# A change to a kernel

A Trainium2 kernel in raw Bass. Each change is traced through the code before it is run; then its result is given, and at the end why.

## The inputs

From the reference program:

~~~python
kernel_name = 'mk_conv_seq_d2_conv_nchw512_r4_c5bf84'
~~~

The reference program's inputs, by name, type and shape:

~~~text
x: float32 [8, 128, 32, 32]
L0_conv_ln1_g: float32 [128]
L0_conv_ln1_b: float32 [128]
L0_conv_in_w: float32 [384, 128]
L0_conv_in_b: float32 [384]
L0_conv_out_w: float32 [128, 128]
L0_conv_out_b: float32 [128]
L0_conv_ln2_g: float32 [128]
L0_conv_ln2_b: float32 [128]
L0_conv_fc1_w: float32 [256, 128]
L0_conv_fc1_b: float32 [256]
L0_conv_fc2_w: float32 [128, 256]
L0_conv_fc2_b: float32 [128]
L1_conv_wq: float32 [64, 128]
L1_conv_bq: float32 [64]
L1_conv_wk: float32 [64, 128]
L1_conv_bk: float32 [64]
L1_conv_wv: float32 [64, 128]
L1_conv_bv: float32 [64]
L1_conv_wo: float32 [128, 64]
L1_conv_bo: float32 [128]
~~~

## The kernel

This version passes the check below. Parts that the changes do not touch are left out, as marked.

~~~python
from contextlib import ExitStack
import concourse.bass as bass
from concourse import mybir
F32 = mybir.dt.float32
F32R = mybir.dt.float32r
BF16 = mybir.dt.bfloat16
ACT = mybir.ActivationFunctionType
ALU = mybir.AluOpType
AXIS_X = mybir.AxisListType.X
IMAGES, C, SIDE = 8, 128, 32
WIN = 8
KEYS = WIN * WIN
TOKENS = SIDE * SIDE
HALF = TOKENS // 2
WH = HALF // KEYS
PAIRS = WH // 2
HEADS, DH = 8, 16
QUADS = 4
HIDDEN = 256
E = 64
EPS = 1e-5
SCORE_SCALE = DH ** -0.5
VB = DH + 1
Q_, K_, O_, F1_, F2_ = 0, 1, 2, 3, 5
class Loop:
    def __init__(self, eng, i):
        self.eng, self.i, self.kept = eng, i, {}
    def number(self, a, b):
        if isinstance(self.i, int):
            return a * self.i + b
        if (a, b) not in self.kept:
            self.kept[a, b] = self.eng.snap(self.i * a + b)
        return self.kept[a, b]
    def half(self, c):
        return Half(self, c)
    def halves(self, c):
        both = self.number(2, 2 * c + 2)
        return both + 1 if isinstance(self.i, int) and self.i + c == IMAGES - 1 else both
    def image(self, c, times=1):
        return self.number(times, times * (c + 1))
    def follows(self, c):
        return not isinstance(self.i, int) or self.i + c >= 0
class Half:
    tiles, cols, early = range(4), slice(0, HALF), False
    def __init__(self, loop, c):
        self.loop, self.c, self.par = loop, c, c % 2
    def n(self, back=0, times=1, less=0):
        return self.loop.number(2 * times, times * (self.c - back + 1) - less)
    def of_parity(self, back=0, times=1):
        return self.loop.number(times, times * ((self.c - back) // 2 + 1))
    def follows(self, back):
        return not isinstance(self.loop.i, int) or 2 * self.loop.i + self.c - back >= 0
    def first_image(self):
        return not self.follows(2)
    def second(self):
        return self.follows(1) and not self.follows(2)
class Part(Half):
    def __init__(self, loop, part):
        super().__init__(loop, 1)
        self.part, self.early = part, part == 0
        self.tiles, self.cols = range(2 * part, 2 * part + 2), slice(part * HALF // 2, (part + 1) * HALF // 2)
    def n(self, back=0, times=1, less=0):
        return times * (2 * IMAGES - back + (0 if back else self.part))
def build(nc, x, ln1_g, ln1_b, in_w, in_b, out_w, out_b, ln2_g, ln2_b, fc1_w, fc1_b, fc2_w, fc2_b,
          wq, bq, wk, bk, wv, bv, wo, bo, out):
    ctx = ExitStack()
    with ctx:
        def sb(name, shape, dt=F32):
            return ctx.enter_context(nc.sbuf_tensor(name, shape, dt))
        def sem(name):
            return ctx.enter_context(nc.semaphore(name))
        def sems(name, n):
            return [sem(f"{name}{k}") for k in range(n)]
        in_w_rows = sb("in_w_rows", [128, 3, C])
        out_w_rows = sb("out_w_rows", [128, C])
# ... lines 76 to 91 left out
        head_a = sb("head_a", [128, 2])
        ident = sb("ident", [128, 128])
        neg_ident = sb("neg_ident", [128, 128], BF16)
        minus_half = sb("minus_half", [128, 4])
        table_sink = sb("table_sink", [128, 3])
# ... lines 97 to 102 left out
        xn_tok = sb("xn_tok", [128, 4, C])
        xn = sb("xn", [C, HALF])
        xn_h = sb("xn_h", [C, HALF], F32R)
        xn_l = sb("xn_l", [C, HALF], F32R)
        q_h = sb("q_h", [C, HALF], F32R)
        q_l = sb("q_l", [C, HALF], F32R)
        k_h = sb("k_h", [C, HALF], F32R)
        k_l = sb("k_l", [C, HALF], F32R)
        v_tok = sb("v_tok", [128, PAIRS, C])
        qd_h = sb("qd_h", [C, 2, QUADS, HALF], F32R)
        qd_l = sb("qd_l", [C, 2, QUADS, HALF], F32R)
        kd_h = sb("kd_h", [C, 2, WH, 2, KEYS], F32R)
        kd_l = sb("kd_l", [C, 2, WH, 2, KEYS], F32R)
        vd = sb("vd", [128, 2, WH, 2, VB, QUADS])
        row_max = sb("row_max", [128, 2, HEADS])
        max_wide = sb("max_wide", [128, 2, HEADS, KEYS], BF16)
        probs = sb("probs", [128, 2, 2, QUADS, KEYS])
        inv_sum = sb("inv_sum", [128, HEADS])
        o_tok = sb("o_tok", [128, PAIRS, C])
        o_h = sb("o_h", [C, HALF], F32R)
        o_l = sb("o_l", [C, HALF], F32R)
        y1 = sb("y1", [C, 2, HALF])
        stats2 = sb("stats2", [128, 4, 6])
        mv2 = sb("mv2", [128, 4, 2])
        rstd2 = sb("rstd2", [128, 4])
        yn_tok = sb("yn_tok", [128, 4, C])
        yn_h = sb("yn_h", [C, HALF], F32R)
        yn_l = sb("yn_l", [C, HALF], F32R)
        hid = sb("hid", [128, 2, HALF])
        hid_h = sb("hid_h", [128, 2, HALF], F32R)
        hid_l = sb("hid_l", [128, 2, HALF], F32R)
        y2 = sb("y2", [C, HALF])
        y2_h = sb("y2_h", [C, 2, HALF], F32R)
        y2_l = sb("y2_l", [C, 2, HALF], F32R)
        kv_tok = sb("kv_tok", [128, 2, 4, 2 * E])
        kvT = sb("kvT", [2 * E, E])
        bT = sb("bT", [E, C])
        mT = sb("mT", [C, C])
        m_h = sb("m_h", [C, C], F32R)
        m_l = sb("m_l", [C, C], F32R)
        d_col = sb("d_col", [C, 1])
        out_sb = sb("out_sb", [C, 2, HALF])
        def bank(name):
            return ctx.enter_context(nc.psum_tensor(name, [128, 512], F32))
        p_score = bank("p_score")
        p_scoreT = bank("p_scoreT")
        p_attn = bank("p_attn")
        p_a = [bank("p_a0"), bank("p_a1")]
        p_c = [bank("p_c0"), bank("p_c1")]
        p_d = bank("p_d")
        qkv_w_dma, w_dma, w_late_dma = sem("qkv_w_dma"), sem("w_dma"), sem("w_late_dma")
        ident_set, const_ready = sem("ident_set"), sem("const_ready")
        q_zero_set, v_const_set = sems("q_zero_set", 2), sem("v_const_set")
        wT_ready, wT_kept, bias_ready, bias_kept = sem("wT_ready"), sem("wT_kept"), sem("bias_ready"), sem("bias_kept")
        ob_kept, w_scaled, w_high, w_ready = sem("ob_kept"), sem("w_scaled"), sem("w_high"), sem("w_ready")
        x_dma, x_first_dma = sems("x_dma", 2), sems("x_first_dma", 2)
        x_res_set = sem("x_res_set")
        xT_ready, ln1_stats, ln1_mv, ln1_var, ln1_rstd, xn_tok_set = (
            sem("xT_ready"), sem("ln1_stats"), sem("ln1_mv"), sem("ln1_var"), sem("ln1_rstd"), sem("xn_tok_set"))
        xnT_ready, xn_high, xn_low, xn_full = sem("xnT_ready"), sem("xn_high"), sem("xn_low"), sem("xn_full")
        q_ready, q_high, q_low, k_ready, k_high, k_low = (
            sem("q_ready"), sem("q_high"), sem("q_low"), sem("k_ready"), sem("k_high"), sem("k_low"))
        v_ready, v_kept = sem("v_ready"), sem("v_kept")
        q_high_dma, q_low_dma, v_dma = sem("q_high_dma"), sem("q_low_dma"), sem("v_dma")
        first_q_high_dma, first_q_low_dma = sems("first_q_high_dma", 2), sem("first_q_low_dma")
        kd_high, kd_low = sems("kd_high", 2), sems("kd_low", 2)
        score_ready, max_ready, max_wide_ready = sems("score_ready", 4), sems("max_ready", 4), sems("max_wide_ready", 4)
        scoreT_ready, probs_ready = sems("scoreT_ready", 4), sems("probs_ready", 4)
        attn_ready, inv_ready, o_tok_ready = sems("attn_ready", 4), sems("inv_ready", 4), sems("o_tok_ready", 4)
        oT_ready, o_high, o_low, proj_ready, y1_ready = (
            sem("oT_ready"), sem("o_high"), sem("o_low"), sem("proj_ready"), sem("y1_ready"))
        yT_ready, ln2_stats, ln2_mv, ln2_var, ln2_rstd, yn_tok_set = (
            sem("yT_ready"), sem("ln2_stats"), sem("ln2_mv"), sem("ln2_var"), sem("ln2_rstd"), sem("yn_tok_set"))
        ynT_ready, yn_high, yn_low = sem("ynT_ready"), sem("yn_high"), sem("yn_low")
        fc1_ready, hid_high, hid_full, hid_low = sems("fc1_ready", 2), sems("hid_high", 2), sems("hid_full", 2), sems("hid_low", 2)
        fc2_ready, y2_ready, y2_high, y2_low = sem("fc2_ready"), sem("y2_ready"), sem("y2_high"), sem("y2_low")
        kv_ready, kv_kept = sem("kv_ready"), sem("kv_kept")
        kvT_ready, kvT_kept, bT_ready, bT_kept = sem("kvT_ready"), sem("kvT_kept"), sem("bT_ready"), sem("bT_kept")
        mT_ready, mT_kept, m_high, m_low, d_kept = sem("mT_ready"), sem("mT_kept"), sem("m_high"), sem("m_low"), sem("d_kept")
        fin_ready, fin_kept = sems("fin_ready", 2), sems("fin_kept", 2)
        out_dma = sems("out_dma", 2)
        exp_table, silu_table = sem("exp_table"), sem("silu_table")
        pool_waits, pe_waits, dve_waits = sem("pool_waits"), sem("pe_waits"), sem("dve_waits")
        Q_HIGH_ELSEWHERE, Q_LOW_ELSEWHERE = 2, 1
        QKV_W_LOADS, W_LOADS, W_LATE_LOADS = 4, 12, 5
        def col(k, n=1, rows=128):
            return cols[0:rows, k:k + n]
        def in_windows(half, v):
            return half.rearrange("p (v win row c) -> p v win row c", v=2, win=4, row=WIN)[:, v]
        def in_rows(half, v):
            return half.rearrange("p (v row win c) -> p v win row c", v=2, row=WIN, win=4)[:, v]
        def c_banks(h):
            return p_a if h.early else p_c
        def x_of(h):
            return (x_first if h.first_image() else x_in)[:, h.par, :]
        def x_landed(h):
            return (x_first_dma[h.par], 16) if h.first_image() else (x_dma[h.par], h.of_parity(2, times=16))
        def norm_banks(h):
            return p_c if h.second() else p_a
        def images(eng, prologue, step_even, step_odd, epilogue):
            prologue(Loop(eng, 0))
            first, last = Loop(eng, 0), Loop(eng, IMAGES - 1)
            step_even(first, more=True, c=False)
            step_odd(first, more=True, d=False)
            with eng.Fori(1, IMAGES - 1) as i:
                body = Loop(eng, i)
                step_even(body, more=True, c=True)
                step_odd(body, more=True, d=True)
            step_even(last, more=False, c=True)
            step_odd(last, more=False, d=True)
            epilogue(last)
        block = ctx.enter_context(nc.Block())
        @block.sync
        def _(sp):
            def load(dst, src, done=w_dma):
                sp.dma_start(dst, src).then_inc(done, 16)
            def column(v, n=1):
                return v.rearrange("(n p) -> p n", n=n)
# ... lines 221 to 273 left out
                sp.wait_ge(q_low, h.n())
                for j in range(QUADS):
                    head_pair = slice(32 * j, 32 * j + 32)
                    sp.dma_start(qd_l[head_pair, h.par, j, :].bitcast(F32), q_l[head_pair, :].bitcast(F32)
                                 ).then_inc(q_low_dma, 16)
            def spread_v(h):
                sp.wait_ge(v_kept, h.n())
                if h.follows(2):
                    sp.wait_ge(attn_ready[PAIRS - 1], h.n(2))
                slot = vd[:, h.par].rearrange("row (p win) a d j -> row p win a (d j)", win=2)
                for a in range(2):
                    for win in range(2):
                        sp.dma_start(slot[64 * a:64 * a + 64, :, win, a, 0:KEYS],
                                     v_tok[64 * win:64 * win + 64, :, 64 * a:64 * a + 64]).then_inc(v_dma, 16)
            def store(loop, c):
                for half in range(2):
                    dst = out.rearrange("b c (h row) win -> b h c (row win)", h=2)[loop.number(1, c), half]
                    sp.wait_ge(fin_kept[half], loop.image(c))
                    sp.dma_start(dst, out_sb[:, half, :]).then_inc(out_dma[half], 16)
            def prologue(loop):
                load_x(loop.half(2))
                sp.wait_ge(q_zero_set[0], 2)
                spread_first_q(loop.half(0))
                sp.wait_ge(v_const_set, 5)
                spread_v(loop.half(0))
                load_late()
                sp.wait_ge(q_zero_set[1], 2)
            def step_even(loop, more, c):
                if more and c:
                    load_x(loop.half(2))
                spread_q(loop.half(1))
                spread_v(loop.half(1))
            def step_odd(loop, more, d):
                if more:
                    load_x(loop.half(3))
                    spread_q(loop.half(2))
                    spread_v(loop.half(2))
                if d:
                    store(loop, -1)
            def epilogue(loop):
                store(loop, 0)
                for half in range(2):
                    sp.wait_ge(out_dma[half], 16 * IMAGES)
            images(sp, prologue, step_even, step_odd, epilogue)
        @block.gpsimd
        def _(pool):
            pool.memset(ident[:], 0.0).then_inc(ident_set, 1)
            pool.wait_ge(ident_set, 1)
            pool.affine_select(out=ident[:], in_=ident[:], compare_op=ALU.not_equal, fill=1.0, base=0,
                               pattern=[[-1, 128]], channel_multiplier=1).then_inc(ident_set, 1)
            pool.wait_ge(ident_set, 2)
            pool.tensor_scalar(neg_ident[:], ident[:], -1.0, None, ALU.mult).then_inc(const_ready, 1)
            pool.memset(minus_half[:], -0.5).then_inc(const_ready, 1)
            pool.memset(vd[:], 0.0).then_inc(v_const_set, 1)
            pool.wait_ge(v_const_set, 1)
            def set_sum_columns(s):
                for a in range(2):
                    pool.memset(vd[64 * a:64 * a + 64, s, :, a, DH, :], 1.0).then_inc(v_const_set, 1)
            def waited():
                pool.sem_inc(pool_waits, 1)
            def residual(h):
                pool.wait_ge(*x_landed(h))
                if h.follows(2):
                    pool.wait_ge(y1_ready, h.n(2))
                waited()
                for v in range(2):
                    last = pool.tensor_scalar(in_windows(x_res[:, h.par, :], v), in_rows(x_of(h), v),
                                              out_b2[:, 0:1], None, ALU.add)
                last.then_inc(x_res_set, 1)
            def rstd(h, mv, mv_set, var_set, out_, out_set, read):
                pool.wait_ge(mv_set, h.n())
                if h.follows(1):
                    pool.wait_ge(read, h.n(1))
                waited()
                tiles = slice(h.tiles[0], h.tiles[-1] + 1)
                pool.tensor_scalar(out_[:, tiles], mv[:, tiles, 1], EPS, None, ALU.add).then_inc(var_set, 1)
                pool.wait_ge(var_set, h.n())
                pool.tensor_tensor(out_[:, tiles], out_[:, tiles], minus_half[:, tiles], ALU.pow).then_inc(out_set, 1)
            def k_low_block(h):
                if h.follows(2):
                    pool.wait_ge(scoreT_ready[PAIRS - 1], h.n(2))
                pool.wait_ge(k_low, h.n())
                waited()
                pool.tensor_scalar(kd_l[:, h.par, :, 0, :], k_l[:].bitcast(F32).rearrange("p (win k) -> p win k", k=KEYS),
                                   head_a[:, 0:1], None, ALU.mult).then_inc(kd_low[0], 1)
            def hidden_low(h, t):
                pool.wait_ge(hid_high[t], h.n())
                pool.wait_ge(hid_full[t], h.n())
                if h.follows(1):
                    pool.wait_ge(fc2_ready, h.n(1))
                pool.tensor_tensor(hid_l[:, t], hid[:, t], hid_h[:, t].bitcast(F32), ALU.subtract
                                   ).then_inc(hid_low[t], 1)
            def y2_low_part(h):
                pool.wait_ge(y2_high, h.n())
                pool.tensor_tensor(y2_l[:, h.par, h.cols], y2[:, h.cols], y2_h[:, h.par, h.cols].bitcast(F32), ALU.subtract
                                   ).then_inc(y2_low, 1)
            def rstd1_of(h):
                rstd(h, mv1, ln1_mv, ln1_var, rstd1, ln1_rstd, xn_tok_set)
            def rstd2_of(h):
                rstd(h, mv2, ln2_mv, ln2_var, rstd2, ln2_rstd, yn_tok_set)
            def qkv_weights_low():
                pool.wait_ge(w_high, 1)
                pool.tensor_tensor(wl[:, 0:2], w_full[:, 0:2], wh[:, 0:2].bitcast(F32), ALU.subtract).then_inc(w_ready, 1)
            def weights_low():
                pool.wait_ge(w_high, 2)
                pool.tensor_tensor(wl[:, 2:7], w_full[:, 2:7], wh[:, 2:7].bitcast(F32), ALU.subtract).then_inc(w_ready, 1)
# ... lines 380 to 390 left out
            def prologue(loop):
                rstd1_of(loop.half(0))
                qkv_weights_low()
                pool.wait_ge(w_ready, 1)
                set_sum_columns(0)
                set_sum_columns(1)
                pool.wait_ge(v_const_set, 5)
                rstd1_of(loop.half(1))
                spread_first_q(loop.half(0))
                pool.memset(qd_h[:, 1].bitcast(F32), 0.0).then_inc(q_zero_set[1], 1)
                pool.memset(qd_l[:, 1].bitcast(F32), 0.0).then_inc(q_zero_set[1], 1)
            def step(loop, b, with_a, with_next, with_c, with_tail, with_last=False):
                a, next_a, c, tail = loop.half(b.c + 1), loop.half(b.c + 2), loop.half(b.c - 1), loop.half(b.c - 2)
                if with_tail:
                    y2_low_part(tail)
                if with_c:
                    rstd2_of(c)
                if with_c and not with_tail:
                    residual(b)
                if with_a and with_c:
                    residual(a)
                if with_a:
                    k_low_block(a)
                if with_next:
                    rstd1_of(next_a)
                if not with_c:
                    weights_low()
                    pool.wait_ge(ob_kept, 1)
                    residual(b)
                if with_c:
                    hidden_low(c, 0)
                if with_last:
                    rstd2_of(Part(loop, 0))
                if with_c:
                    hidden_low(c, 1)
            def step_even(loop, more, c):
                step(loop, loop.half(0), True, more, c, c)
            def step_odd(loop, more, d):
                step(loop, loop.half(1), more, more, True, d, not more)
            def epilogue(loop):
                early, late = Part(loop, 0), Part(loop, 1)
                rstd2_of(late)
                y2_low_part(loop.half(0))
                y2_low_part(early)
                y2_low_part(late)
            images(pool, prologue, step_even, step_odd, epilogue)
        @block.tensor
        def _(pe):
            def three_passes(dst, blocks, moving):
                passes = [(weight, moving_part) for (b_h, b_l), (m_h, m_l) in zip(blocks, moving)
                          for weight, moving_part in ((b_h, m_h), (b_h, m_l), (b_l, m_h))]
                for k, (weight, moving_part) in enumerate(passes):
                    last = pe.matmul(dst, weight, moving_part, start=k == 0, stop=k == len(passes) - 1)
                return last
            def weights(b):
                return wh[:, b, :], wl[:, b, :]
            def load_qkv_weights(other):
                pe.wait_ge(qkv_w_dma, 16 * QKV_W_LOADS)
                for k in range(3):
                    last = pe.transpose(p_score[:, C * k:C * k + C], in_w_rows[:, k, :], ident[:])
                last.then_inc(wT_ready, 1)
                a_transpose(other)
                pe.wait_ge(wT_kept, 1)
                for k in range(3):
                    last = pe.matmul(p_d[:, k:k + 1], wT[:, k, :], col(B1), start=True, stop=True)
                last.then_inc(bias_ready, 1)
            def load_weights():
                pe.wait_ge(w_dma, 16 * W_LOADS)
                pe.wait_ge(xn_tok_set, 2)
                pe.wait_ge(xn_full, 2)
                blocks = [out_w_rows[:]] + [fc1_rows[:, k, :] for k in range(2)] + \
                         [fc2_rows[:, 0:C], fc2_rows[:, C:2 * C]] + [kv_rows[:]]
                for k, weight in enumerate(blocks):
                    pe.transpose(p_c[k // 4][:, C * (k % 4):C * (k % 4) + C], weight, ident[:])
                pe.transpose(p_c[1][:, 2 * C:3 * C], wo_rows[:], ident[:]).then_inc(wT_ready, 1)
            def load_biases():
                pe.wait_ge(wT_kept, 2)
                pe.wait_ge(bias_kept, 1)
                for k in range(2):
                    pe.matmul(p_d[:, 3 + k:4 + k], wT[:, 4 + k, :], col(B2), start=True, stop=True)
                pe.matmul(p_d[:, 8:9], wT[:, 3, :], qkv_b[:, 2:3], start=True, stop=True).then_inc(bias_ready, 1)
            def a_transpose(h):
                pe.wait_ge(*x_landed(h))
                if h.follows(2):
                    pe.wait_ge(v_kept, h.n(1))
                for t in range(4):
                    last = pe.transpose(norm_banks(h)[0][:, C * t:C * t + C], x_of(h)[:, C * t:C * t + C], ident[:])
                last.then_inc(xT_ready, 1)
            def a_back(h):
                pe.wait_ge(xn_tok_set, h.n())
                if h.follows(2):
                    pe.wait_ge(k_high, h.n(1))
                if h.follows(2):
                    pe.wait_ge(k_low, h.n(1))
                for t in range(4):
                    last = pe.transpose(norm_banks(h)[1][:, C * t:C * t + C], xn_tok[:, t, :], ident[:])
                last.then_inc(xnT_ready, 1)
            def a_q(h):
                pe.wait_ge(xn_high, h.n())
                pe.wait_ge(xn_low, h.n())
                if h.second():
                    pe.wait_ge(v_kept, h.n(1))
                three_passes(p_a[0][:], [weights(Q_)], [(xn_h[:], xn_l[:])]).then_inc(q_ready, 1)
            def a_k(h):
                pe.wait_ge(xn_full, h.n())
                if h.second():
                    pe.wait_ge(k_high, h.n(1))
                    pe.wait_ge(k_low, h.n(1))
                three_passes(p_a[1][:], [weights(K_)], [(xn_h[:], xn_l[:])]).then_inc(k_ready, 1)
            def a_v(h):
                pe.wait_ge(q_high, h.n())
                pe.wait_ge(q_low, h.n())
                for p in range(PAIRS):
                    last = pe.matmul(p_a[0][:, C * p:C * p + C], xn[:, C * p:C * p + C], wv_cols[:],
                                     start=True, stop=True)
                last.then_inc(v_ready, 1)
            def b_score(h, p):
                if p == 0:
                    pe.wait_ge(q_high_dma, h.n(times=16 * QUADS, less=16 * Q_HIGH_ELSEWHERE))
                    if not h.follows(1):
                        pe.wait_ge(first_q_high_dma[0], 16)
                        pe.wait_ge(first_q_high_dma[1], 16)
                    pe.wait_ge(kd_high[0], h.n())
                    pe.wait_ge(kd_high[1], h.n())
                    if h.follows(1):
                        pe.wait_ge(max_ready[PAIRS - 1], h.n(1))
                else:
                    pe.wait_ge(max_ready[p - 1], h.n())
                for j in range(QUADS):
                    for win, rows in ((1, 2 * KEYS), (0, KEYS)):
                        last = pe.matmul(p_score[0:rows, 2 * KEYS * j:2 * KEYS * (j + 1)],
                                         qd_h[:, h.par, j, 2 * KEYS * p:2 * KEYS * p + rows],
                                         kd_h[:, h.par, 2 * p + win], start=True, stop=True)
                last.then_inc(score_ready[p], 1)
            def b_scoreT(h, p):
# ... lines 526 to 536 left out
                for win in range(2):
                    window = 2 * p + win
                    for k, (kd, qd) in enumerate(((kd_h, qd_h), (kd_h, qd_l), (kd_l, qd_h))):
                        pe.matmul(dst[:, win], kd[:, h.par, window], qd[:, h.par, :, KEYS * window:KEYS * (window + 1)],
                                  start=win == 0 and k == 0, stop=False, skip_group_check=True)
                pe.wait_ge(max_wide_ready[p], h.n())
                for j in range(QUADS):
                    last = pe.matmul(dst[:, :, j, :], max_wide[:, p % 2, 2 * j:2 * j + 2, :],
                                     neg_ident[:], start=False, stop=j == QUADS - 1, skip_group_check=True)
                last.then_inc(scoreT_ready[p], 1)
            def b_attn(h, p):
# ... lines 548 to 554 left out
                for j in range(QUADS):
                    for win in range(2):
                        last = pe.matmul(p_attn[64 * win:64 * win + 64, 2 * VB * j:2 * VB * (j + 1)],
                                         probs[:, p % 2, win, j, :],
                                         vd[:, h.par, 2 * p + win, :, :, j].rearrange("row a d -> row (a d)"),
                                         start=True, stop=True)
                last.then_inc(attn_ready[p], 1)
            def c_transpose(h):
# ... lines 563 to 569 left out
                for t in h.tiles:
                    last = pe.transpose(c_banks(h)[0][:, C * t:C * t + C], o_tok[:, t, :], ident[:])
                last.then_inc(oT_ready, 1)
            def c_project(h):
                pe.wait_ge(o_high, h.n())
                pe.wait_ge(o_low, h.n())
                pe.wait_ge(w_ready, 2)
                three_passes(c_banks(h)[0][:, h.cols], [weights(O_)], [(o_h[:, h.cols], o_l[:, h.cols])]
                             ).then_inc(proj_ready, 1)
            def c_yT(h):
                pe.wait_ge(y1_ready, h.n())
                for t in h.tiles:
                    last = pe.transpose(c_banks(h)[0][:, C * t:C * t + C], y1[:, h.par, C * t:C * t + C], ident[:])
                last.then_inc(yT_ready, 1)
            def c_back(h):
                pe.wait_ge(yn_tok_set, h.n())
                for t in h.tiles:
                    last = pe.transpose(c_banks(h)[0][:, C * t:C * t + C], yn_tok[:, t, :], ident[:])
                last.then_inc(ynT_ready, 1)
            def c_fc1(h, t):
                pe.wait_ge(yn_high, h.n())
                pe.wait_ge(yn_low, h.n())
                if t == 1 and not h.early:
                    if h.follows(1):
                        pe.wait_ge(kv_kept, h.n(1))
                three_passes(c_banks(h)[t][:, h.cols], [weights(F1_ + t)], [(yn_h[:, h.cols], yn_l[:, h.cols])]
                             ).then_inc(fc1_ready[t], 1)
            def c_fc2(h):
                pe.wait_ge(hid_high[0], h.n())
                pe.wait_ge(hid_low[0], h.n())
                pe.wait_ge(hid_high[1], h.n())
                pe.wait_ge(hid_low[1], h.n())
                three_passes(c_banks(h)[1][:, h.cols], [weights(F2_), weights(F2_ + 1)],
                             [(hid_h[:, t, h.cols], hid_l[:, t, h.cols]) for t in range(2)]).then_inc(fc2_ready, 1)
            def c_kv(h):
                pe.wait_ge(y2_ready, h.n())
                for t in h.tiles:
                    last = pe.matmul(c_banks(h)[1][:, C * t:C * t + C], y2[:, C * t:C * t + C], wT[:, 8, :],
                                     start=True, stop=True)
                last.then_inc(kv_ready, 1)
            def d_kvT(loop, c, tiles=range(8)):
                pe.wait_ge(kv_kept, loop.halves(c) - 1 if tiles[-1] < 7 else loop.halves(c))
                if loop.follows(c - 1):
                    pe.wait_ge(fin_kept[1], loop.image(c - 1))
                for n in tiles:
                    tile = kv_tok[:, n // 4, n % 4]
                    side = slice(E * (n % 2), E * (n % 2) + E)
                    last = pe.matmul(p_d[side, 0:E], tile[:, E:2 * E], tile[:, 0:E], start=n < 2, stop=n > 5)
                if tiles[-1] == 7:
                    last.then_inc(kvT_ready, 1)
            def d_bT(loop, c):
                pe.wait_ge(kvT_kept, loop.image(c))
                pe.sem_inc(pe_waits, 1)
                pe.matmul(p_d[0:E, 0:C], kvT[:], wT[:, 9, :], start=True, stop=True).then_inc(bT_ready, 1)
            def d_mT(loop, c):
                pe.wait_ge(bT_kept, loop.image(c))
                if not loop.follows(c - 1):
                    pe.wait_ge(w_late_dma, 16 * W_LATE_LOADS)
                pe.matmul(p_d[:, 0:C], wq_rows[:], bT[:], start=True, stop=True)
                pe.matmul(p_d[:, C:C + 1], bT[:], col(BQ, rows=E), start=True, stop=True).then_inc(mT_ready, 1)
            def d_final(loop, c, half, dst):
                if half == 0:
                    pe.wait_ge(m_high, loop.image(c))
                    pe.wait_ge(m_low, loop.image(c))
                    pe.wait_ge(d_kept, loop.image(c))
                    pe.wait_ge(y2_low, loop.halves(c))
                elif dst is p_d:
                    pe.wait_ge(fin_kept[0], loop.image(c))
                three_passes(dst[:], [(m_h[:], m_l[:])], [(y2_h[:, half], y2_l[:, half])]
                             ).then_inc(fin_ready[half], 1)
            def prologue(loop):
                a = loop.half(0)
                pe.wait_ge(ident_set, 2)
                a_transpose(a)
                load_qkv_weights(loop.half(1))
                a_back(a)
                pe.wait_ge(w_ready, 1)
                a_q(a)
                a_k(a)
                a_back(loop.half(1))
                a_v(a)
                pe.wait_ge(const_ready, 4)
            def step(loop, b, with_a, with_next, with_c, with_tail, with_d, with_last=False):
                a, next_a, c, tail = loop.half(b.c + 1), loop.half(b.c + 2), loop.half(b.c - 1), loop.half(b.c - 2)
                b_score(b, 0)
                if not with_c:
                    a_q(a)
                if with_a and with_c:
                    a_back(a)
                if with_c:
                    c_transpose(c)
                b_score(b, 1)
                b_scoreT(b, 0)
                if not with_c:
                    a_k(a)
                if with_c:
                    c_project(c)
                b_score(b, 2)
                if with_tail:
                    c_fc2(tail)
                b_attn(b, 0)
                if with_c:
                    c_yT(c)
                if with_tail:
                    c_kv(tail)
                if with_a and with_c:
                    a_q(a)
                    a_k(a)
                b_scoreT(b, 1)
                b_score(b, 3)
                if with_d:
                    d_kvT(loop, -1)
                b_attn(b, 1)
                if with_a:
                    a_v(a)
                if with_d:
                    d_bT(loop, -1)
                b_scoreT(b, 2)
                if with_d:
                    d_mT(loop, -1)
                if not with_c:
                    load_weights()
                if with_next:
                    a_transpose(next_a)
                if with_c:
                    c_back(c)
                if with_last:
                    c_transpose(Part(loop, 0))
                b_attn(b, 2)
                if with_d:
                    d_final(loop, -1, 0, p_d)
                b_scoreT(b, 3)
                if with_last:
                    c_project(Part(loop, 0))
                if with_c:
                    c_fc1(c, 0)
                    c_fc1(c, 1)
                if with_d:
                    d_final(loop, -1, 1, p_d)
                if not with_c:
                    load_biases()
                b_attn(b, 3)
            def step_even(loop, more, c):
                step(loop, loop.half(0), True, more, c, c, False)
            def step_odd(loop, more, d):
                step(loop, loop.half(1), more, more, True, d, d, not more)
            def epilogue(loop):
                early, late = Part(loop, 0), Part(loop, 1)
# ... lines 718 to 742 left out
        def _(act):
            def load_exp_table(h):
                if h.follows(1):
                    act.wait_ge(exp_table, h.n(1))
                act.activation(table_sink[:, 0:1], ident[:, 0:1], ACT.Exp).then_inc(exp_table, 1)
            def load_silu_table(h):
                if h.follows(1):
                    act.wait_ge(silu_table, h.n(1))
                act.activation(table_sink[:, 1:2], ident[:, 0:1], ACT.Silu).then_inc(silu_table, 1)
            def load_qkv_weights():
                act.wait_ge(wT_ready, 1)
                act.activation(wT[:, 0:3, :], p_score[:, 0:3 * C], ACT.Copy).then_inc(wT_kept, 1)
                act.wait_ge(wT_kept, 1)
                act.activation(w_full[:, Q_:K_ + 1, :], wT[:, 0:2, :], ACT.Copy, scale=col(G1)).then_inc(w_scaled, 1)
                act.activation(wv_cols[:].rearrange("p (a d j) -> p a d j", a=2, d=DH),
                               wT[:, 2, :].rearrange("p (j a d) -> p a d j", j=QUADS, a=2), ACT.Copy, scale=col(G1))
                act.wait_ge(w_scaled, 1)
                act.activation(wh[:, 0:2], w_full[:, 0:2], ACT.Copy).then_inc(w_high, 1)
# ... lines 761 to 770 left out
            def first_xn(h):
                act.wait_ge(xnT_ready, h.n())
                if h.follows(1):
                    act.wait_ge(q_ready, h.n(1))
                if h.follows(1):
                    act.wait_ge(v_ready, h.n(1))
                for v in range(2):
                    last = act.activation(in_windows(xn_h[:], v), in_rows(norm_banks(h)[1][:], v), ACT.Copy)
                last.then_inc(xn_high, 1)
                act.wait_ge(xn_low, h.n())
                for v in range(2):
                    last = act.activation(in_windows(xn[:], v), in_rows(norm_banks(h)[1][:], v), ACT.Copy)
                last.then_inc(xn_full, 1)
# ... lines 784 to 793 left out
            def a_q(h):
                act.wait_ge(q_ready, h.n())
                if h.follows(1):
                    act.wait_ge(q_high_dma, h.n(1, times=16 * QUADS, less=16 * Q_HIGH_ELSEWHERE))
                if h.second():
                    act.wait_ge(first_q_high_dma[0], 16)
                    act.wait_ge(first_q_high_dma[1], 16)
                act.activation(q_h[:], p_a[0][:], ACT.Identity, bias=qkv_b[:, 0:1]).then_inc(q_high, 1)
            def a_k(h):
                act.wait_ge(k_ready, h.n())
                if h.follows(1):
                    act.wait_ge(kd_high[0], h.n(1))
                if h.follows(1):
                    act.wait_ge(kd_high[1], h.n(1))
                act.activation(k_h[:], p_a[1][:], ACT.Identity, bias=qkv_b[:, 1:2]).then_inc(k_high, 1)
            def a_k_block(h, a):
                if h.follows(2):
                    act.wait_ge(scoreT_ready[PAIRS - 1], h.n(2))
                act.wait_ge(k_high, h.n())
                act.activation(kd_h[:, h.par, :, a, :], k_h[:].bitcast(F32).rearrange("p (win k) -> p win k", k=KEYS),
                               ACT.Copy, scale=head_a[:, a:a + 1]).then_inc(kd_high[a], 1)
            def a_v(h):
                act.wait_ge(v_ready, h.n())
                if h.follows(1):
                    act.wait_ge(v_dma, h.n(1, times=16 * 4))
                act.activation(v_tok[:], p_a[0][:], ACT.Copy).then_inc(v_kept, 1)
# ... lines 820 to 823 left out
                        act.wait_ge(attn_ready[p + 2], h.n(1))
                else:
                    act.wait_ge(attn_ready[p - 2], h.n())
                act.activation(probs[:, p % 2], p_scoreT[:].rearrange("row (win j q) -> row win j q", win=2, j=QUADS),
                               ACT.Exp, scale=SCORE_SCALE).then_inc(probs_ready[p], 1)
            def b_widen(h, p):
                act.wait_ge(max_ready[p], h.n())
                act.wait_ge(scoreT_ready[p - 2], h.n())
                act.activation(max_wide[:, p % 2], row_max[:, p % 2].unsqueeze(2).to_broadcast([128, HEADS, KEYS]),
                               ACT.Copy).then_inc(max_wide_ready[p], 1)
            def c_y2(h):
                act.wait_ge(y2_ready, h.n())
                if h.follows(2):
                    act.wait_ge(fin_ready[h.par], h.of_parity(2))
                act.activation(y2_h[:, h.par, h.cols], y2[:, h.cols], ACT.Copy).then_inc(y2_high, 1)
            def c_o(h):
                act.wait_ge(oT_ready, h.n())
                if h.follows(1):
                    act.wait_ge(proj_ready, h.n(1))
                act.activation(o_h[:, h.cols], c_banks(h)[0][:, h.cols], ACT.Copy).then_inc(o_high, 1)
            def c_yn(h):
                act.wait_ge(ynT_ready, h.n())
                if h.follows(1):
                    act.wait_ge(fc1_ready[1], h.n(1))
                act.activation(yn_h[:, h.cols], c_banks(h)[0][:, h.cols], ACT.Copy).then_inc(yn_high, 1)
            def c_silu(h, t):
                act.wait_ge(fc1_ready[t], h.n())
                if h.follows(1):
                    act.wait_ge(fc2_ready, h.n(1))
                if h.follows(1):
                    act.wait_ge(hid_low[t], h.n(1))
                act.activation(hid_h[:, t, h.cols], c_banks(h)[t][:, h.cols], ACT.Silu, bias=fc1_b2[:, t:t + 1]
                               ).then_inc(hid_high[t], 1)
                act.activation(hid[:, t, h.cols], c_banks(h)[t][:, h.cols], ACT.Silu, bias=fc1_b2[:, t:t + 1]
                               ).then_inc(hid_full[t], 1)
            def d_out(loop, c, half):
                act.wait_ge(fin_ready[half], loop.image(c))
                if loop.follows(c - 1):
                    act.wait_ge(out_dma[half], loop.image(c - 1, times=16))
                for v in range(2):
                    last = act.activation(in_rows(out_sb[:, half, :], v), in_windows(p_d[:], v), ACT.Identity,
                                          bias=d_col[:, 0:1])
                last.then_inc(fin_kept[half], 1)
            def prologue(loop):
                a = loop.half(0)
                act.wait_ge(ident_set, 2)
                act.activation(table_sink[:, 2:3], ident[:, 0:1], ACT.Exp)
                act.activation(qd_l[:, 0], ident[:, 0:1].unsqueeze(2).to_broadcast([128, QUADS, HALF]), ACT.Copy, scale=0.0
                               ).then_inc(q_zero_set[0], 1)
                load_qkv_weights()
                first_xn(a)
                act.wait_ge(const_ready, 4)
                act.wait_ge(bias_kept, 1)
                a_q(a)
                a_k(a)
                a_k_block(a, 0)
                a_k_block(a, 1)
                a_v(a)
                first_xn(loop.half(1))
            def step(loop, b, with_a, with_next, with_c, with_tail, with_d, with_last=False):
                a, next_a, c, tail = loop.half(b.c + 1), loop.half(b.c + 2), loop.half(b.c - 1), loop.half(b.c - 2)
                load_exp_table(b)
                if with_a and with_c:
                    a_xn(a)
                if not with_c:
                    a_q(a)
                b_exp(b, 0)
                if not with_c:
                    a_k(a)
                    a_k_block(a, 0)
                b_widen(b, 2)
                if with_tail:
                    c_y2(tail)
                if with_a and with_c:
                    a_q(a)
                    a_k(a)
                b_exp(b, 1)
                if with_a and with_c:
                    a_k_block(a, 0)
                if with_a:
                    a_v(a)
                b_exp(b, 2)
                if not with_c:
                    load_weights()
                if with_c:
                    c_yn(c)
                if with_last:
                    c_o(Part(loop, 0))
                if with_a:
                    a_k_block(a, 1)
                if with_d:
                    d_out(loop, -1, 0)
                b_exp(b, 3)
                load_silu_table(b)
                if with_c:
                    c_silu(c, 0)
                    c_silu(c, 1)
                if not with_last:
                    c_o(b)
                if with_d and not with_last:
                    d_out(loop, -1, 1)
            def step_even(loop, more, c):
                step(loop, loop.half(0), True, more, c, c, False)
            def step_odd(loop, more, d):
                step(loop, loop.half(1), more, more, True, d, d, not more)
            def epilogue(loop):
                early, late = Part(loop, 0), Part(loop, 1)
# ... lines 931 to 944 left out
        def _(dve):
            dve.memset(qd_h[:, 0].bitcast(F32), 0.0).then_inc(q_zero_set[0], 1)
            def load_qkv_biases():
                dve.wait_ge(bias_ready, 1)
                dve.tensor_tensor(qkv_b[:], p_d[:, 0:3], col(INB, 3), ALU.add).then_inc(bias_kept, 1)
            def load_biases():
                dve.wait_ge(w_late_dma, 16 * W_LATE_LOADS)
                dve.wait_ge(bias_ready, 2)
                dve.tensor_tensor(fc1_b2[:], p_d[:, 3:5], col(FC1B, 2), ALU.add)
                dve.tensor_tensor(out_b2[:], p_d[:, 8:9], col(OUTB), ALU.add).then_inc(ob_kept, 1)
            def head_columns():
                dve.wait_ge(ident_set, 2)
                heads = ident[:].rearrange("p (j a d) -> p a j d", j=QUADS, a=2)
                for a in range(2):
                    dve.tensor_reduce(head_a[:, a:a + 1], heads[:, a], mybir.AxisListType.XY, ALU.add
                                      ).then_inc(const_ready, 1)
            def statistics(h, src, ready, stats, stats_set):
                dve.wait_ge(ready, h.n())
                for t in h.tiles:
                    last = dve.bn_stats(stats[:, t, :], src[:, C * t:C * t + C])
                last.then_inc(stats_set, 1)
# ... lines 966 to 973 left out
            def normalise(h, dst, src, mv, rstd, rstd_set, done, read):
# ... lines 975 to 977 left out
                for t in h.tiles:
                    last = dve.tensor_scalar(dst[:, t, :], src[:, C * t:C * t + C], mv[:, t, 0:1], rstd[:, t:t + 1],
                                             ALU.subtract, ALU.mult)
                last.then_inc(done, 1)
            def a_stats(h):
                statistics(h, norm_banks(h)[0], xT_ready, stats1, ln1_stats)
            def a_aggregate(h):
                aggregate(h, stats1, ln1_stats, mv1, ln1_mv, xn_tok_set)
            def a_norm(h):
                normalise(h, xn_tok, norm_banks(h)[0], mv1, rstd1, ln1_rstd, xn_tok_set, xnT_ready)
# ... lines 988 to 995 left out
            def a_q(h):
                dve.wait_ge(q_high, h.n())
                if h.follows(1):
                    dve.wait_ge(q_low_dma, h.n(1, times=16 * QUADS, less=16 * Q_LOW_ELSEWHERE))
                if h.second():
                    dve.wait_ge(first_q_low_dma, 16)
                dve.scalar_tensor_tensor(q_l[:], p_a[0][:], qkv_b[:, 0:1], q_h[:].bitcast(F32),
                                         ALU.add, ALU.subtract).then_inc(q_low, 1)
            def a_k(h):
                dve.wait_ge(k_high, h.n())
                if h.follows(1):
                    dve.wait_ge(kd_low[0], h.n(1))
                if h.follows(1):
                    dve.wait_ge(kd_low[1], h.n(1))
                dve.scalar_tensor_tensor(k_l[:], p_a[1][:], qkv_b[:, 1:2], k_h[:].bitcast(F32),
                                         ALU.add, ALU.subtract).then_inc(k_low, 1)
            def a_k_low_block(h, a=1):
                if h.follows(2):
                    dve.wait_ge(scoreT_ready[PAIRS - 1], h.n(2))
                dve.wait_ge(k_low, h.n())
                dve.tensor_scalar(kd_l[:, h.par, :, a, :], k_l[:].bitcast(F32).rearrange("p (win k) -> p win k", k=KEYS),
                                  head_a[:, a:a + 1], None, ALU.mult).then_inc(kd_low[a], 1)
            def b_max(h, p):
                dve.wait_ge(score_ready[p], h.n())
# ... lines 1020 to 1035 left out
            def b_norm(h, p):
                dve.wait_ge(attn_ready[p], h.n())
                if p == 0:
                    if h.follows(1):
                        dve.wait_ge(oT_ready, h.n(1))
                heads = p_attn[:, 0:HEADS * VB].rearrange("row (h d) -> row h d", h=HEADS)
                dve.reciprocal(inv_sum[:], heads[:, :, DH]).then_inc(inv_ready[p], 1)
                dve.wait_ge(inv_ready[p], h.n())
                dve.tensor_tensor(o_tok[:, p, :].rearrange("row (h d) -> row h d", h=HEADS), heads[:, :, 0:DH],
                                  inv_sum[:].unsqueeze(2).to_broadcast([128, HEADS, DH]), ALU.mult
                                  ).then_inc(o_tok_ready[p], 1)
            def c_o(h):
                dve.wait_ge(o_high, h.n())
                if h.follows(1):
                    dve.wait_ge(proj_ready, h.n(1))
                dve.tensor_tensor(o_l[:, h.cols], c_banks(h)[0][:, h.cols], o_h[:, h.cols].bitcast(F32), ALU.subtract
                                  ).then_inc(o_low, 1)
# ... lines 1053 to 1059 left out
            def c_stats(h):
                statistics(h, c_banks(h)[0], yT_ready, stats2, ln2_stats)
                aggregate(h, stats2, ln2_stats, mv2, ln2_mv, yn_tok_set)
            def c_norm(h):
                normalise(h, yn_tok, c_banks(h)[0], mv2, rstd2, ln2_rstd, yn_tok_set, ynT_ready)
            def c_yn(h):
                dve.wait_ge(yn_high, h.n())
                dve.tensor_tensor(yn_l[:, h.cols], c_banks(h)[0][:, h.cols], yn_h[:, h.cols].bitcast(F32), ALU.subtract
                                  ).then_inc(yn_low, 1)
# ... lines 1069 to 1083 left out
            def d_kvT(loop, c):
                dve.wait_ge(kvT_ready, loop.image(c))
                dve.tensor_scalar(kvT[:], p_d[:, 0:E], 1.0 / TOKENS, None, ALU.mult).then_inc(kvT_kept, 1)
            def d_bT(loop, c):
                dve.wait_ge(bT_ready, loop.image(c))
                dve.tensor_copy(bT[:], p_d[0:E, 0:C]).then_inc(bT_kept, 1)
            def d_mT(loop, c):
# ... lines 1091 to 1093 left out
                if loop.follows(c - 1):
                    dve.wait_ge(fin_kept[1], loop.image(c - 1))
                dve.tensor_tensor(mT[:], p_d[:, 0:C], ident[:], ALU.add).then_inc(mT_kept, 1)
                dve.tensor_tensor(d_col[:], p_d[:, C:C + 1], col(BO), ALU.add).then_inc(d_kept, 1)
                dve.wait_ge(mT_kept, loop.image(c))
# ... lines 1099 to 1107 left out
            def d_out_last(loop):
                dve.wait_ge(fin_ready[1], loop.image(0))
                dve.wait_ge(out_dma[1], loop.image(-1, times=16))
                for v in range(2):
                    last = dve.tensor_scalar(in_rows(out_sb[:, 1, :], v), in_windows(p_a[0][:], v), d_col[:, 0:1],
                                             None, ALU.add)
                last.then_inc(fin_kept[1], 1)
            def prologue(loop):
                a, other = loop.half(0), loop.half(1)
                head_columns()
                a_stats(a)
                a_aggregate(a)
                a_norm(a)
                a_stats(other)
                a_aggregate(other)
                load_qkv_biases()
                a_xn(a)
                a_norm(other)
                a_q(a)
                a_k(a)
                a_k_low_block(a, 0)
                a_k_low_block(a, 1)
                a_xn(other)
            def step(loop, b, with_a, with_next, with_c, with_tail, with_d, with_last=False):
                a, next_a, c, tail = loop.half(b.c + 1), loop.half(b.c + 2), loop.half(b.c - 1), loop.half(b.c - 2)
                b_max(b, 0)
                b_widen(b, 0)
                if not with_c:
                    a_q(a)
                if with_c:
                    c_o(c)
                b_max(b, 1)
                b_widen(b, 1)
                if with_c:
                    c_y1(c)
                b_max(b, 2)
                if with_a and with_c:
                    a_xn(a)
                if with_tail:
                    c_y2(tail)
                b_norm(b, 0)
                if with_c:
                    c_stats(c)
                if with_tail:
                    c_kv(tail)
                if with_a and with_c:
                    a_q(a)
                b_max(b, 3)
                if with_d:
                    d_kvT(loop, -1)
                if with_c:
                    c_norm(c)
                if with_a:
                    a_k(a)
                if with_d:
                    d_bT(loop, -1)
                b_norm(b, 1)
                b_widen(b, 3)
                if with_d:
                    d_mT(loop, -1)
                if with_next:
                    a_stats(next_a)
                if with_c:
                    c_yn(c)
                if with_next:
                    a_aggregate(next_a)
                if with_last:
                    c_o(Part(loop, 0))
                b_norm(b, 2)
                if with_a:
                    a_k_low_block(a)
                if with_last:
                    c_y1(Part(loop, 0))
                if with_next:
                    a_norm(next_a)
                if not with_c:
                    load_biases()
                b_norm(b, 3)
            def step_even(loop, more, c):
                step(loop, loop.half(0), True, more, c, c, False)
            def step_odd(loop, more, d):
                step(loop, loop.half(1), more, more, True, d, d, not more)
            def epilogue(loop):
                early, late = Part(loop, 0), Part(loop, 1)
# ... lines 1192 to 1214 left out
_INS = ['x', 'L0_conv_ln1_g', 'L0_conv_ln1_b', 'L0_conv_in_w', 'L0_conv_in_b', 'L0_conv_out_w', 'L0_conv_out_b',
        'L0_conv_ln2_g', 'L0_conv_ln2_b', 'L0_conv_fc1_w', 'L0_conv_fc1_b', 'L0_conv_fc2_w', 'L0_conv_fc2_b',
        'L1_conv_wq', 'L1_conv_bq', 'L1_conv_wk', 'L1_conv_bk', 'L1_conv_wv', 'L1_conv_bv', 'L1_conv_wo', 'L1_conv_bo']
def kernel(**inputs):
# ... lines 1219 to 1223 left out
    for name in _INS:
        a = np.ascontiguousarray(inputs[name])
        arrays[f"in_{name}"] = a
        args.append(nc.dram_tensor(f"in_{name}", a.shape, mybir.dt.from_np(a.dtype), kind="ExternalInput").ap())
    args.append(nc.dram_tensor("out", (IMAGES, C, SIDE, SIDE), F32, kind="ExternalOutput").ap())
# ... lines 1229 to 1232 left out
~~~

## The check

Each version is built for the chip and then run in the instruction-level simulator with its race detector on. The run must end, and the outputs must be finite and agree with the reference within bounds. A version can fail by a data race, a semaphore race, a deadlock, NaN or inf, wrong values, a read of memory that it has not written, or a refusal by the build. The simulator fills memory that was never written with NaN and refuses most reads of bytes that still belong to an earlier tile. The race detector takes semaphore waits and drains, with what follows from them, as order. Queue order serves between TensorE's matmuls and transposes, except in the row-tile case below; on another engine it does not order a compute instruction's write after an earlier compute instruction's read, whatever the distance. It also counts as data races, when nothing orders them, two engines on one PSUM bank and 32-partition quadrant, reads included; two matmuls from different row tiles of one tiling mode into one bank and quadrant; and two Pool instructions in which different Q7 cores both read or both write the same 16 partitions, the cores being counted from each operand's start partition. A wait on an engine's compute instruction covers its earlier compute instructions. Most reads of SBUF or PSUM bytes last written under another tensor's name are refused, padding included.

## Change 1, to the kernel above

~~~diff
--- before.py
+++ after.py
@@ -444,11 +444,16 @@
                 return last
             def weights(b):
                 return wh[:, b, :], wl[:, b, :]
+            def keep_clock(n):
+                pe.wait_ge(const_ready, 1)
+                for _ in range(n):
+                    pe.matmul(p_attn[:, 0:C], neg_ident[:], neg_ident[:], start=True, stop=True)
             def load_qkv_weights(other):
                 pe.wait_ge(qkv_w_dma, 16 * QKV_W_LOADS)
                 for k in range(3):
                     last = pe.transpose(p_score[:, C * k:C * k + C], in_w_rows[:, k, :], ident[:])
                 last.then_inc(wT_ready, 1)
+                keep_clock(8)
                 a_transpose(other)
                 pe.wait_ge(wT_kept, 1)
                 for k in range(3):
@@ -640,9 +645,12 @@
             def prologue(loop):
                 a = loop.half(0)
                 pe.wait_ge(ident_set, 2)
+                keep_clock(12)
                 a_transpose(a)
                 load_qkv_weights(loop.half(1))
+                keep_clock(8)
                 a_back(a)
+                keep_clock(24)
                 pe.wait_ge(w_ready, 1)
                 a_q(a)
                 a_k(a)
~~~

### Trace

1. The diff, hunk by hunk.
 - Hunk 1a defines `keep_clock(n)`: `pe.wait_ge(const_ready, 1)`, then n matmuls with `neg_ident` as both operands into `p_attn[:, 0:C]`, with no increment.
 - Hunk 1b calls `keep_clock(8)` in `load_qkv_weights`, between the `wT_ready` transposes and `a_transpose(other)`.
 - Hunk 2 calls `keep_clock(12)` after `pe.wait_ge(ident_set, 2)`, then 8 before `a_back(a)` and 24 after it.
 - The total is 12+8+8+24 = 52 matmuls and four waits. No allocation changes.

2. Operand legality. `neg_ident` is [128, 128] BF16 in SBUF, so stationary and moving are both 128 by 128. The output is 128 fp32 columns, 512 bytes of the 2 KiB bank `p_attn`. Both operands share one dtype and every matmul has `start=True, stop=True`. The operands are legal.

3. Does the scratch output damage `p_attn`? The next visible writer is `b_attn`, also on TensorE, later in queue order, with `start=True` for each block of 2*VB = 34 columns, 4*34 = 136 in all. `b_norm` on VectorE reads `p_attn[:, 0:136]` only after `attn_ready[p]`, which is raised by a later TensorE instruction; the Trainium skill's TensorE page says matmuls start and complete in program order. The printed part of `b_attn` rewrites every column `b_norm` reads, on both 64-row halves. All the scratch matmuls use K = 128, so there is one row tile. Some lines of `b_attn` are left out; the printed ones close the value question.

4. Can the new wait block for ever? The Pool path to `const_ready` is memset of `ident`, `affine_select`, wait on `ident_set` 2, then `tensor_scalar(neg_ident...)`. Nothing there needs TensorE. A value of 1 always arrives, and nothing printed lowers the semaphore. The deadlock question is answered by that chain.

5. Who raises `const_ready`? There are four increments of 1:
 - Pool: `pool.tensor_scalar(neg_ident[:], ident[:], -1.0, None, ALU.mult).then_inc(const_ready, 1)`.
 - Pool: `pool.memset(minus_half[:], -0.5).then_inc(const_ready, 1)`.
 - VectorE, twice: `head_columns`, for a in 0 and 1, `dve.tensor_reduce(head_a...).then_inc(const_ready, 1)`.
 
 The printed older waits, in the TensorE and ScalarE prologues, are both `wait_ge(const_ready, 4)`. Four is the full sum, so every increment has arrived whatever the order.

6. Which increment meets a wait for 1? `head_columns` waits only for `ident_set` 2, the same condition as Pool's `neg_ident` instruction. After it, Pool and VectorE run independently. VectorE has `dve.memset(qd_h[:, 0]...)` in front, QUADS*HALF = 4*512 = 2048 elements per partition, about 2.1 µs at one per cycle. That may let Pool arrive first in time, but speed is not an order. No semaphore makes VectorE wait for `neg_ident`. So 1 may be Pool's `neg_ident` or VectorE's first reduce: two engines' unordered increments can both meet the same wait.

7. What follows for the data? In the VectorE-first order, TensorE passes `wait_ge(const_ready, 1)` and reads `neg_ident` while Pool may still be writing it. TensorE's other earlier wait, `ident_set` 2, is satisfied before `neg_ident` begins, so it gives no cover. The 12 matmuls of the first call are thus not ordered after the write. The same fault can appear as a data race, or as a read of unwritten bytes if VectorE really wins. Its root is the ambiguous wait.

8. Do later calls behave differently? The second follows `qkv_w_dma`, whose loads do not depend on `neg_ident`. The calls around `a_back` follow `wT_kept` from ScalarE, which waits on `wT_ready`; nothing in that printed chain names `neg_ident`. Pool's `rstd1_of` comes after `neg_ident` in Pool's stream and feeds `xn_tok_set`, which `a_back` awaits; that helps only the last call of 24, too late for the first.

9. Values would survive if Pool arrives first, because the scratch results are discarded. A NaN in `p_attn` would also be overwritten before `b_norm`. Wrong output is therefore unlikely.

10. Weighing. The certain fault on every schedule is the partial-count wait on a semaphore raised by two unordered engines, met at the first `keep_clock(12)`. The unordered read of `neg_ident` is its consequence and ranks second; an unwritten read depends on timing. The forecast is a semaphore race on `const_ready`.

Verdict before the run: it fails with a semaphore race (chance of passing: 5 in 100).

### Result

The version failed with a semaphore race.

~~~text
SemaphoreRace: PE (I-463) waits for semaphore $104 const_ready >= 1, which can be met by DVE (I-2386) (incremented it to 1) and also by Pool (I-238) (incremented it to 3), Pool (I-239) (incremented it to 4): on hardware the wait may pass after either.
~~~

## Trying a fix

Step 6 found it: DVE's I-2386, which takes `const_ready` to 1, is a `head_columns` reduce; Pool's I-238 and I-239, here reaching 3 and 4, are the `neg_ident` and `minus_half` writes. The repair needs a count that includes `neg_ident`; the full sum, 4, does.

~~~diff
--- before.py
+++ after.py
@@ -446,5 +446,5 @@
                 return wh[:, b, :], wl[:, b, :]
             def keep_clock(n):
-                pe.wait_ge(const_ready, 1)
+                pe.wait_ge(const_ready, 4)
                 for _ in range(n):
                     pe.matmul(p_attn[:, 0:C], neg_ident[:], neg_ident[:], start=True, stop=True)
~~~

Four needs both Pool increments and both VectorE reduces, so their order no longer matters and `neg_ident` is written before every scratch matmul. Pool's chain and `head_columns` need nothing from TensorE, so the first call cannot block. The total is the one the prologue already awaits. The remaining risk is an access to `p_attn` in a left-out line; the printed reader comes after `attn_ready`. All 52 scratch matmuls stay, though the first group starts after the reduces. Chance of passing: 94 in 100.

The patched version passed the check.

The run confirms that waiting for 4 in `keep_clock` ends the race; the patched version was not run on a chip. It cures the fault but adds more order than needed: the scratch matmuls read only `neg_ident`, yet now also wait for `minus_half` and both `head_columns` reduces, behind VectorE's `qd_h` memset. The printed code shows no other partial wait on `const_ready`.

## Why change 1 failed

A wait for a count names an event only if no unordered increment can meet it in that event's place; the race message reports a wait that breaks this rule. Before the change, both printed waits on `const_ready` asked for the full sum.

On a chip the wait could likewise pass early. Wrong outputs are unlikely there (not run), since `b_attn` overwrites what `b_norm` reads.

The trace in hindsight. Steps 5 and 6 hold and decided it. Recounted: 12+8+8+24 = 52 matmuls in four calls, 4*512 = 2048 memset elements, 4*34 = 136 columns.

The result settles the doubt in step 6, "That may let Pool arrive first in time": VectorE brought the count to 1 in this run. The unordered read of `neg_ident` in step 7 is gone from the patched version, since a count of 4 includes the increment on its write. Step 3 leaned on a partly left-out `b_attn`, but the race does not rest on those lines.

To carry over. When a change adds a wait for part of a semaphore's total, list every increment of it by engine: each one that the wait does not count, and that can meet the wait in place of one that it counts, must be ordered after the wait or after the increments that it counts. Where that does not hold, as here, wait for the full sum or use a semaphore with the one intended increment.
